# A change to a kernel

A Trainium2 kernel in raw Bass. Each change is traced through the code before it is run; then its result is given, and at the end why.

## The inputs

From the reference program:

~~~python
kernel_name = 'mk_recurrent_d2_jaxref_r4_5af280'
~~~

The reference program's inputs, by name, type and shape:

~~~text
L0_attn_x: float32 [2, 2048, 256]
L0_attn_W_Q: float32 [256, 256]
L0_attn_W_K: float32 [256, 256]
L0_attn_W_V: float32 [256, 256]
L0_attn_W_o: float32 [256, 256]
L0_ffn_centroids: float32 [8, 256]
L0_ffn_ln_g: float32 [8, 256]
L0_ffn_ln_b: float32 [8, 256]
L0_ffn_w1: float32 [8, 1024, 256]
L0_ffn_b1: float32 [8, 1024]
L0_ffn_w2: float32 [8, 256, 1024]
L0_ffn_b2: float32 [8, 256]
L1_attn_Wqkv: float32 [256, 768]
L1_attn_bqkv: float32 [768]
L1_attn_Wproj: float32 [256, 256]
L1_attn_bproj: float32 [256]
L1_ffn_norm_weight: float32 [256]
L1_ffn_gate_weight: bfloat16 [8, 256]
L1_ffn_gate_bias: bfloat16 [8]
L1_ffn_mlp1_weight: bfloat16 [8, 512, 256]
L1_ffn_mlp1_bias: bfloat16 [8, 512]
L1_ffn_mlp2_weight: bfloat16 [8, 256, 256]
L1_ffn_mlp2_bias: bfloat16 [8, 256]
~~~

## The kernel

This version passes the check below. Parts that the changes do not touch are left out, as marked.

~~~python
from contextlib import ExitStack
import numpy as np
import concourse.bass as bass
from concourse import mybir
F32 = mybir.dt.float32
BF16 = mybir.dt.bfloat16
I32 = mybir.dt.int32
U32 = mybir.dt.uint32
ALU = mybir.AluOpType
ACT = mybir.ActivationFunctionType
AX = mybir.AxisListType
P = 128
D = 256
KD = D // P
H = 16
DH = D // H
HG = 4
NG = H // HG
GW = HG * DH
S = 2048
NB = 2
TS = S // P
NT = NB * TS
NU = NG * NB
NE = 8
F0 = 1024
F1 = 256
EPS = 1e-5
SLOT0 = 40
SLOT1 = 72
CH = 512
CT = CH // P
NC = S // CH
NPART = 6
KR = NPART * DH
MR = 2
BIG = -1.0e30
C_ID, C_UP, C_MQ, C_MK, C_ONE, C_K128, C_SLOT, C_PICK = 0, 128, 256, 384, 512, 640, 704, 784
C_COLS = 792
def constant_table():
    t = np.zeros((P, C_COLS), np.float32)
    r = np.arange(P)
    t[:, C_ID:C_ID + P] = np.eye(P)
    t[:, C_UP:C_UP + P] = r[:, None] < r[None, :]
    t[:, C_MQ:C_MQ + P] = np.where(r[None, :] > r[:, None], BIG, 0)
    t[:, C_MK:C_MK + P] = np.where(r[:, None] > r[None, :], BIG, 0)
    t[:, C_ONE:C_ONE + P] = 1
    t[:, C_K128:C_K128 + 64] = 128 * np.arange(64)
    t[:, C_SLOT:C_SLOT + 80] = np.arange(80)
    t[:, C_PICK:C_PICK + NE] = NE - np.arange(NE)
    return t
def rotary_tables():
    inv = np.float32(1.0) / np.float32(10000.0) ** (np.arange(0, DH, 2, dtype=np.float32) / np.float32(DH))
    f = np.arange(S, dtype=np.float32)[:, None] * inv[None, :].astype(np.float32)
    lay = lambda a: np.ascontiguousarray(a.reshape(TS, P, DH // 2).transpose(1, 0, 2).reshape(P, -1))
    return lay(np.cos(f).astype(np.float32)), lay(np.sin(f).astype(np.float32))
class Core:
    def __init__(self, nc, stack):
        self.nc, self.stack, self.held = nc, stack, []
    def sb(self, name, shape, dt=F32, stack=None):
        return (stack or self.stack).enter_context(self.nc.sbuf_tensor(name, shape, dt))
    def ps(self, name, cols, dt=F32, stack=None):
        return (stack or self.stack).enter_context(self.nc.psum_tensor(name, [P, cols], dt))
    def sem(self, name):
        return self.stack.enter_context(self.nc.semaphore(name))
    def phase_sem(self, name):
        self.held.append(self.nc.alloc_semaphore(name))
        return self.held[-1]
    def end_phase(self):
        self.nc.clear_and_free_semaphores(self.held)
        self.held = []
        self.nc.all_engine_barrier()
    def dram(self, name, shape, dt=F32):
        return self.nc.dram_tensor(name, shape, dt).ap()
def bc(ap, axis, n):
    ap = ap.unsqueeze(axis)
    shape = list(ap.shape)
    shape[axis] = n
    return ap.to_broadcast(shape)
# ... lines 80 to 91 left out
        def _(sp):
            sp.dma_start(T.cst[:, :], T.cst_dram).then_inc(cst_in, 16)
        @block.gpsimd
        def _(pool):
            pool.memset(T.zero[:, :], 0.0).then_inc(zero_done, 1)
        @block.vector
        def _(dve):
            dve.wait_ge(cst_in, 16)
            dve.tensor_copy(T.idb[:, :], T.idf)
            dve.tensor_copy(T.mqb[:, :], T.cst[:, C_MQ:C_MQ + P])
            dve.tensor_copy(T.mkb[:, :], T.cst[:, C_MK:C_MK + P])
def merge_stats(dve, bs, mean, dif, var, merged, call):
    dve.tensor_tensor(mean, bs[:, :, 1], bs[:, :, 4], ALU.add).then_inc(merged, 1)
    dve.tensor_tensor(dif, bs[:, :, 1], bs[:, :, 4], ALU.subtract).then_inc(merged, 1)
    dve.tensor_tensor(var, bs[:, :, 2], bs[:, :, 5], ALU.add).then_inc(merged, 1)
    dve.wait_ge(merged, 6 * call + 3)
    dve.tensor_scalar(mean, mean, 0.5, None, ALU.mult).then_inc(merged, 1)
    dve.tensor_tensor(dif, dif, dif, ALU.mult).then_inc(merged, 1)
    dve.tensor_scalar(var, var, 1.0 / D, EPS, ALU.mult, ALU.add).then_inc(merged, 1)
    dve.wait_ge(merged, 6 * call + 6)
    return dve.scalar_tensor_tensor(var, dif, 0.25, var, ALU.mult, ALU.add)
def norm_project(core, T, L, x_dram, w_dram, X):
    nc = core.nc
    W3 = 3 * D
    NQ = 4
    TQ = NT // NQ
    NPAIR = NT // 2
    with ExitStack() as st:
# ... lines 120 to 155 left out
        if L:
# ... lines 157 to 172 left out
            squared = sem("squared")
        def pairs(eng, lo, hi, body):
            with eng.Fori(0, (hi - lo) // 2) as j:
                for v in range(2):
                    body(2 * j + (lo + v), v)
        def pipelined(eng, far, ahead, behind, upcoming, over):
# ... lines 179 to 181 left out
            for q in range(NQ):
                lo, hi = NPAIR // NQ * q, NPAIR // NQ * (q + 1)
                def body(p, v):
                    ahead(p + far, (v + far) % 2, q)
                    behind(p, v, q)
# ... lines 187 to 194 left out
        with nc.Block() as block:
# ... lines 196 to 251 left out
                def rows(k, q):
                    merge_stats(dve, quarter(bs[k], q), quarter(mean[k], q), quarter(dif[k], q),
                                quarter(var[k], q), merged, calls[0]).then_inc(var_ok[k], 1)
                    calls[0] += 1
                def invert(k, q):
                    dve.wait_ge(std_ok[k], q + 1)
                    dve.reciprocal(quarter(rstd[k], q), quarter(std[k], q)).then_inc(rstd_ok[k], 1)
                    dve.wait_ge(rstd_ok[k], q + 1)
                def upcoming(q):
                    if q == 0:
                        dve.wait_ge(x_in[0], 16)
                        for t in range(TQ):
                            dve.bn_stats(bs[0][:, t, :], X[:, t, :]).then_inc(stat, 1)
                    dve.wait_ge(stat, TQ * (q + 1))
                    rows(0, q)
                    invert(0, q)
                    if q + 1 < NQ:
                        dve.wait_ge(x_in[q + 1], 16)
                def second_norm(q):
                    invert(1, q)
                    dve.wait_ge(xn_out, 16 * (q + 1))
                    for t in range(TQ * q, TQ * q + TQ):
                        dve.tensor_scalar(X[:, t, :], X[:, t, :], mean[1][:, t:t + 1], rstd[1][:, t:t + 1],
                                          ALU.subtract, ALU.mult)
                def over(q):
                    if L == 0:
                        rows(1, q)
                        if q:
                            second_norm(q - 1)
                        if q == NQ - 1:
                            second_norm(q)
# ... lines 283 to 330 left out
            if L == 0:
                @block.gpsimd
                def _(pool):
                    for e in range(NE):
                        pool.wait_ge(xn_kept, NT // NE * e + 2)
                        pool.dma_start(T.w1[:, e, :, :], T.w1_dram[e].rearrange("(k p) f -> p k f", p=P))\
                            .then_inc(T.w1_in, 16)
                        pool.dma_start(T.w2[:, e, :, :], T.w2_dram[e].rearrange("(k p) d -> p k d", p=P))\
                            .then_inc(T.w2_in, 16)
                        lo, hi = (SLOT0 + 2) * e // NE, (SLOT0 + 2) * (e + 1) // NE
                        pool.dma_start(T.sorted_dram[0].rearrange("(s p) d -> p s d", p=P)[:, lo:hi, :],
                                       bc(T.zero[:, :], 1, hi - lo)).then_inc(T.cleared[0], 16)
            else:
                @block.gpsimd
# ... lines 345 to 371 left out
                def root(k, q):
                    act.wait_ge(var_ok[k], q + 1)
                    act.activation(std[k][:, TQ * q:TQ * q + TQ], var[k][:, TQ * q:TQ * q + TQ], ACT.Sqrt)\
                        .then_inc(std_ok[k], 1)
                def over(q):
                    if L == 0:
                        root(1, q)
                def copy_x(p, v, q):
                    for u in range(2):
                        n = 2 * p + u
                        act.wait_ge(transposed, n + 5)
                        act.wait_ge(projected, n + 1)
                        act.copy(xT[2 * v + u][:, :], psT[u][:, 0:D]).then_inc(xT_ready, 1)
# ... lines 385 to 401 left out
            def _(pe):
                pe.sem_inc(transposed, 4)
                pe.sem_inc(projected, 4)
                def turn(p, v, q):
                    for u in range(2):
                        n = 2 * p + u
                        pe.wait_ge(xn_ready, n + 1)
                        pe.wait_ge(xT_ready, n + 1)
                        for k in range(KD):
                            t = pe.transpose(psT[u][:, k * P:k * P + P], xs[2 * v + u][:, k * P:k * P + P],
                                             T.idf)
                        t.then_inc(transposed, 1)
# ... lines 414 to 432 left out
                pe.wait_ge(w_in, 16 if L else 32)
                pipelined(pe, 1, turn, project, lambda q: None, lambda q: None)
        core.end_phase()
def scores_of_layer1(core, T):
    nc = core.nc
    G = 4
    NGR = NT // G
# ... lines 440 to 464 left out
            def _(sp):
                sp.dma_start(nw[:, :], T.nw_dram.partition_broadcast(P)).then_inc(tab_in, 16)
                sp.dma_start(gw[:, :, :], T.gw_dram.rearrange("(k p) n -> p k n", p=P)).then_inc(tab_in, 16)
                sp.dma_start(gb[:, :], T.gb_dram.partition_broadcast(P)).then_inc(tab_in, 16)
# ... lines 469 to 488 left out
            def _(act):
                act.sem_inc(copied, 2)
                act.wait_ge(mean_ok, 1)
                act.activation(std[:, :], ms[:, :], ACT.Sqrt).then_inc(std_ok, 1)
                for g in range(NGR):
                    act.wait_ge(transposed, g + 1)
                    act.wait_ge(scored, g + 1)
                    act.copy(nT[g % 2][:, :], psT[g % 2][:, :]).then_inc(copied, 1)
# ... lines 497 to 520 left out
def route(core, T, L):
    nc = core.nc
    NCH = L + 1
    NV = NCH * NT
    NS = (SLOT1 if L else SLOT0) + 2
    with ExitStack() as st:
# ... lines 527 to 557 left out
        with nc.Block() as block:
            @block.vector
            def _(dve):
                done = [0]
                def then(ins):
                    done[0] += 1
                    ins.then_inc(step, 1)
                    dve.wait_ge(step, done[0])
# ... lines 566 to 597 left out
                then(dve.tensor_reduce(eidf[:, :], past[:, :, :], AX.X, ALU.add))
                then(dve.tensor_scalar(eidf[:, :], eidf[:, :], float(NE - 1), None, ALU.min))
                dve.tensor_copy(T.eid[:, 0:NS], eidf[:, :])
                then(dve.tensor_tensor(where[:, :, :], src[:, :, :], tot[:, :, :], ALU.subtract))
# ... lines 602 to 617 left out
            def _(act):
                if L:
                    act.wait_ge(differ, 1)
                    act.activation(ex[:, 1, :], ex[:, 0, :], ACT.Exp).then_inc(expd, 1)
            @block.tensor
            def _(pe):
                pe.wait_ge(onehot, 1)
                flat = oh[:, :, :].rearrange("p t e -> p (t e)")
                pe.matmul(psR[:, 0:NV * NE], T.cst[:, C_UP:C_UP + P], flat, start=True, stop=True)
                pe.matmul(psS[:, 0:NV * NE], T.cst[:, C_ONE:C_ONE + P], flat, start=True, stop=True)\
                    .then_inc(ranked, 1)
            if L == 0:
                @block.gpsimd
                def _(pool):
                    pool.wait_ge(placed, 1)
                    scatter(T, L, pool, scattered)
                    pool.wait_ge(scattered, 16 * NV)
        core.end_phase()
def scatter(T, L, pool, scattered):
    pool.wait_ge(T.cleared[L], 16 if L else 16 * NE)
    for v in range((L + 1) * NT):
        rows = T.nf[:, v % NT, :] if L else T.X[:, v, :]
        pool.indirect_dma_start(
            out=T.sorted_dram[L], out_offset=bass.IndirectOffsetOnAxis(ap=T.pos[:, v:v + 1], axis=0),
            in_=rows, in_offset=None).then_inc(scattered, 16)
def experts0(core, T):
    nc = core.nc
    with ExitStack() as st:
# ... lines 646 to 648 left out
        FC = F0 // P
# ... lines 650 to 677 left out
        NS = SLOT0
# ... lines 679 to 706 left out
                def bias1(s):
                    e = dve.value_load(T.eid[0:1, bass.ds(s, 1)], min_val=0, max_val=NE - 1)
                    dve.wait_ge(hidden, s + 3)
                    dve.wait_ge(h_turned, s + 1)
                    dve.tensor_tensor(h[:, :], psH[:, :], b1[:, bass.ds(e * F0, F0)], ALU.add)\
                        .then_inc(h_ready, 1)
                def bias2(s, u, k_out):
                    e = dve.value_load(T.eid[0:1, bass.ds(s, 1)], min_val=0, max_val=NE - 1)
                    dve.wait_ge(result, s + 2)
                    dve.wait_ge(y_out[u], k_out)
                    dve.tensor_tensor(y[u][:, :], psY[:, 0:D], b2[:, bass.ds(e * D, D)], ALU.add)\
                        .then_inc(y_ready, 1)
# ... lines 719 to 729 left out
                def affine(u, s):
                    e = act.value_load(T.eid[0:1, bass.ds(s, 1)], min_val=0, max_val=NE - 1)
                    act.wait_ge(x_turned, s + 3)
                    act.wait_ge(hidden, s + 1)
                    for k in range(KD):
                        a = act.activation(xT[u][:, k, :], psT[:, k * P:k * P + P], ACT.Identity,
                                           scale=gbf[:, bass.ds(e * 4 + k, 1)],
                                           bias=gbf[:, bass.ds(e * 4 + 2 + k, 1)])
                    a.then_inc(xT_ready, 1)
# ... lines 739 to 758 left out
                def turn_x(u, s, loads):
                    pe.wait_ge(x_in[u], 16 * loads)
                    pe.wait_ge(xT_ready, s + 1)
                    for k in range(KD):
                        t = pe.transpose(psT[:, k * P:k * P + P], xs[u][:, k * P:k * P + P], T.idf)
                    t.then_inc(x_turned, 1)
                def layer1(u, s):
                    e = pe.value_load(T.eid[0:1, bass.ds(s, 1)], min_val=0, max_val=NE - 1)
                    pe.wait_ge(xT_ready, s + 2)
                    pe.wait_ge(h_ready, s + 1)
                    for n in range(2):
                        for k in range(KD):
                            m = pe.matmul(psH[:, n * 512:n * 512 + 512], xT[u][:, k, :],
                                          w1f[:, bass.ds(e * (KD * F0) + k * F0 + n * 512, 512)],
                                          start=(k == 0), stop=(k == KD - 1))
                    m.then_inc(hidden, 1)
# ... lines 775 to 796 left out
def experts1(core, T):
    nc = core.nc
    with ExitStack() as st:
# ... lines 800 to 802 left out
        W = 2 * F1
        NPT = 3
        NP = SLOT1 // 2
        KF = F1 // P
# ... lines 807 to 847 left out
        pair_of = lambda ap, n: ap[n] if isinstance(n, int) else ap[bass.ds(n, 1)].rearrange("n p s d -> (n p) s d")
        def over_pairs(eng, lo, hi, body):
            with eng.Fori(0, (hi - lo) // 2) as q:
                for v in range(2):
                    body(2 * q + (lo + v), (lo + v) % 2)
        def uses(n, u):
            return 8 * (n - u)
        with nc.Block() as block:
            @block.sync
# ... lines 857 to 865 left out
                def load(n, u):
                    sp.wait_ge(x_turned, n + 1)
                    sp.dma_start(xs[u][:, :, :], pair_of(xd, n)).then_inc(x_in[u], 16)
# ... lines 869 to 873 left out
            def _(pool):
                pool.memset(row[:, :], 0.0).then_inc(row_ok, 1)
                pool.wait_ge(row_ok, 1)
                pool.memset(row[0:1, :], 1.0).then_inc(row_ok, 1)
            @block.vector
            def _(dve):
                dve.sem_inc(clipped, 1)
                pair = psP[:, :].rearrange("p (s f) -> p s f", s=2)
                def activate(n, u):
                    def then(ins, k):
                        ins.then_inc(step, 1)
                        dve.wait_ge(step, 5 * n + k)
                    dve.wait_ge(hidden, n + 3)
                    dve.tensor_scalar(g[:, :, :], pair[:, :, 0:F1], 7.0, None, ALU.min).then_inc(g_ready, 1)
                    dve.tensor_scalar(lin[:, :, :], pair[:, :, F1:W], 7.0, -7.0, ALU.min, ALU.max)\
                        .then_inc(clipped, 1)
                    dve.wait_ge(sig_ready, n + 1)
# ... lines 891 to 901 left out
            def _(act):
# ... lines 903 to 906 left out
                def copy_x(n, u):
                    act.wait_ge(x_turned, n + 3)
                    act.wait_ge(hidden, n + 1)
                    act.copy(xT[u][:, :, :, :].rearrange("p s k t -> p (s k t)"), psX[u][:, 0:2 * D])\
                        .then_inc(xT_ready, 1)
                def sigmoid(n):
                    act.wait_ge(g_ready, n + 1)
                    act.activation(sg[:, :, :], g[:, :, :], ACT.Sigmoid, scale=1.702).then_inc(sig_ready, 1)
                def copy_a(n):
                    act.wait_ge(a_turned, n + 3)
                    act.wait_ge(result, n + 1)
                    act.copy(aT[:, :, :], psA[:, :].rearrange("p (s c) -> p s c", s=2)[:, :, 0:NPT * F1])\
                        .then_inc(aT_ready, 1)
                def copy_y(n, u):
                    act.wait_ge(result, n + 2)
                    act.wait_ge(y_out[u], uses(n, u) + 16)
                    act.copy(y[u][:, :, :].rearrange("p s d -> p (s d)"), psY[u][:, :]).then_inc(y_ready, 1)
                def store_y(n, u):
                    act.wait_ge(y_ready, n + 3)
                    act.dma_start(pair_of(yd, n), y[u][:, :, :]).then_inc(y_out[u], 16)
# ... lines 927 to 931 left out
                copy_a(0)
                def body(n, u):
                    copy_x(n + 2, u)
                    sigmoid(n + 1)
                    copy_y(n - 1, 1 - u)
                    copy_a(n)
                    store_y(n - 1, 1 - u)
                over_pairs(act, 1, NP - 1, body)
                copy_y(NP - 2, 0)
                copy_a(NP - 1)
# ... lines 942 to 945 left out
            def _(pe):
# ... lines 947 to 954 left out
                def turn_x(n, u):
                    pe.wait_ge(x_in[u], uses(n, u) + 16)
                    pe.wait_ge(xT_ready, n + 1)
                    for s in range(2):
                        for k in range(KD):
                            c = (s * KD + k) * P
                            t = pe.transpose(psX[u][:, c:c + P], xs[u][:, s, k * P:k * P + P], T.idb[:, :])
                    t.then_inc(x_turned, 1)
                def layer1(n, u):
                    es = [expert(2 * n + s) for s in range(2)]
                    pe.wait_ge(xT_ready, n + 3)
                    pe.wait_ge(clipped, n + 1)
                    for s, e in enumerate(es):
                        for k in range(KD):
                            pe.matmul(psP[:, s * W:s * W + W], xT[u][:, s, k, :],
                                      w1f[:, bass.ds(e * (KD * W) + k * W, W)], start=(k == 0), stop=False)
                        m = pe.matmul(psP[:, s * W:s * W + W], row[:, :], b1h[:, bass.ds(e * W, W)],
                                      start=False, stop=True)
                    m.then_inc(hidden, 1)
                def turn_a(n, u):
                    pe.wait_ge(split, n + 1)
                    pe.wait_ge(aT_ready, n + 1)
                    for s in range(2):
                        for a in range(NPT):
                            for k in range(KF):
                                c = s * 1024 + a * F1 + k * P
                                t = pe.transpose(psA[:, c:c + P], parts[u][:, a, s, k * P:k * P + P], T.idb[:, :])
                    t.then_inc(a_turned, 1)
                def layer2(n, u):
                    es = [expert(2 * n + s) for s in range(2)]
                    pe.wait_ge(aT_ready, n + 2)
                    pe.wait_ge(y_ready, n + 1)
                    for s, e in enumerate(es):
                        dst = psY[u][:, s * D:s * D + D]
                        for a in range(NPT):
                            for k in range(KF):
                                c = a * F1 + k * P
                                pe.matmul(dst, aT[:, s, c:c + P], w2f[:, bass.ds(e * (KF * D) + k * D, D)],
                                          start=(a == 0 and k == 0), stop=False)
                        m = pe.matmul(dst, row[:, :], b2h[:, bass.ds(e * D, D)], start=False, stop=True)
                    m.then_inc(result, 1)
# ... lines 996 to 1000 left out
                turn_a(0, 0)
                def body(n, u):
                    layer1(n + 1, 1 - u)
                    turn_x(n + 2, u)
                    layer2(n - 1, 1 - u)
                    turn_a(n, u)
                over_pairs(pe, 1, NP - 1, body)
                layer2(NP - 2, 0)
                turn_a(NP - 1, 1)
                layer2(NP - 1, 1)
        core.end_phase()
def combine(core, T, L, O, x_dram, w_dram, out_dram):
    nc = core.nc
    NPAIR = NT // 2
    with ExitStack() as st:
# ... lines 1016 to 1021 left out
        RY = 4
# ... lines 1023 to 1054 left out
        uses = lambda p, v: 8 * (p - v)
        def over_pairs(eng, body):
            with eng.Fori(0, NPAIR // RY - 1) as j:
                for v in range(RY):
                    body(RY * j + v, v, RY)
            for p in range(NPAIR - RY, NPAIR):
                body(p, p % RY, NPAIR - 1 - p)
        with nc.Block() as block:
            @block.sync
            def _(sp):
# ... lines 1065 to 1069 left out
                def load(p, w4):
                    sp.wait_ge(added, p + 1)
                    sp.dma_start(x[w4][:, :, :], pair(x_dram, p)).then_inc(x_in[w4], 16)
                    sp.wait_ge(mixed, p + 1)
                    sp.dma_start(xn[w4][:, :, :], pair(T.xn_dram, p)).then_inc(x_in[w4], 16)
                def body(p, w4, left):
                    v = w4 % 2
                    sp.wait_ge(added, p + RY + 1)
                    sp.dma_start(pair(out_dram, p), r[v][:, :, :]).then_inc(out[v], 16)
                    if left >= RY:
                        load(p + RY, w4)
                for p in range(RY):
                    load(p, p)
                over_pairs(sp, body)
                for v in range(2):
                    sp.wait_ge(out[v], 16 * (NPAIR // 2 + 1))
            @block.gpsimd
            def _(pool):
                for t in range(NT):
                    p, u = t // 2, t % 2
                    pool.wait_ge(mixed, p + 1)
                    for c in range(L + 1):
                        k = c * NT + t
                        pool.indirect_dma_start(
                            out=(yb if c else ya)[p % RY][:, u, :], out_offset=None, in_=T.result_dram[L],
                            in_offset=bass.IndirectOffsetOnAxis(ap=T.pos[:, k:k + 1], axis=0))\
                            .then_inc(y_in[p % RY], 16)
            @block.vector
            def _(dve):
# ... lines 1099 to 1101 left out
                NSTEP = 3 if L else 2
# ... lines 1103 to 1105 left out
                    def then(ins, k):
                        ins.then_inc(step, 1)
                        if k:
                            dve.wait_ge(step, NSTEP * p + k)
# ... lines 1110 to 1134 left out
                def finish(p, w4):
# ... lines 1136 to 1149 left out
                    dve.tensor_tensor(r[v][:, :, :], s1[v][:, :, :], x[w4][:, :, :], ALU.add).then_inc(added, 1)
                def body(p, w4, left):
                    v = w4 % 2
                    if left >= 1:
                        mix(p + 1, (w4 + 1) % RY)
                    finish(p, w4)
# ... lines 1156 to 1161 left out
                mix(0, 0)
                over_pairs(dve, body)
            @block.scalar
            def _(act):
# ... lines 1166 to 1170 left out
                def stage(p, v):
                    act.wait_ge(turned, p + 1)
                    src = O[:, :, :, :].rearrange("p g t c -> p g (t c)")[:, :, bass.ds(p * (2 * GW), 2 * GW)]
                    act.activation(os_[v][:, :, :].rearrange("p t (g c) -> p g t c", g=NG),
                                   src.rearrange("p g (t c) -> p g t c", t=2), ACT.Copy).then_inc(staged, 1)
                def ahead(p, v):
                    act.wait_ge(turned, p + 3)
                    act.wait_ge(product, p + 1)
                    act.copy(oT[v][:, :, :].rearrange("p t d -> p (t d)"), psT[v][:, :]).then_inc(oT_ready, 1)
                    act.wait_ge(mixed, p + RY + 1)
                    act.wait_ge(added, p + RY - 1)
                    act.activation(g[v][:, :, :], fo[v][:, :, :], ACT.Silu).then_inc(gated, 1)
                def body(p, w4, left):
                    v = w4 % 2
                    if left >= 2:
                        stage(p + 2, v)
                    if left >= 1:
                        ahead(p + 1, 1 - v)
                stage(0, 0)
                stage(1, 1)
                ahead(0, 0)
                over_pairs(act, body)
            @block.tensor
            def _(pe):
                pe.sem_inc(turned, 2)
                pe.sem_inc(product, 2)
                pe.wait_ge(w_in, 32 if L else 16)
                def turn(p, v):
                    pe.wait_ge(staged, p + 1)
                    pe.wait_ge(oT_ready, p + 1)
                    for t in range(2):
                        for k in range(KD):
                            c = (t * KD + k) * P
                            m = pe.transpose(psT[v][:, c:c + P], os_[v][:, t, k * P:k * P + P], T.idf)
                    m.then_inc(turned, 1)
                def body(p, w4, left):
                    v = w4 % 2
                    if left >= 1:
                        turn(p + 1, 1 - v)
                    pe.wait_ge(oT_ready, p + 3)
                    pe.wait_ge(biased, p + 1)
                    for t in range(2):
                        for k in range(KD):
                            m = pe.matmul(psS[v][:, t * D:t * D + D], oT[v][:, t, k * P:k * P + P], w[:, k, :],
                                          start=(k == 0), stop=(k == KD - 1))
                    m.then_inc(product, 1)
                turn(0, 0)
                over_pairs(pe, body)
        core.end_phase()
def unit_maxima():
    return [(c, i4, h, kc) for c in range(NC) for i4 in range(CT) for h in range(HG) for kc in range(c + 1)]
def piece_tiles(c, i4, h, kc):
    return min(CT, CT * (c - kc) + i4 + 1)
PIECES = unit_maxima()
NPIECE = len(PIECES)
NSCORE = sum(CT * (c + 1) * HG for c in range(NC))
NGROUP = NSCORE // HG
AHEAD = [n for n in range(NPIECE) if sum(piece_tiles(*p) for p in PIECES[:n]) >= HG * 58][0]
RING = 3
PSTRIDE = -(-NPIECE // RING) * RING
piece_count = lambda k: PSTRIDE - NPIECE + 1 if k == NPIECE - 1 else 1
def chunk_end(c):
    return sum(p[0] <= c for p in PIECES)
def group_number(c, j):
    return CT * c * (c + 1) // 2 + j
def maxima_steps(which, lo, hi):
    out = []
    for n in range(lo, hi):
        out.append(("max", which) + (n,) + PIECES[n])
        if n + 1 == chunk_end(PIECES[n][0]):
            out.append(("negate", which, PIECES[n][0]))
    return out
def attention_plan(kind):
    turns = [("turn", 1, b % 2, b // 2 % HG, b // (2 * HG)) for b in range(4 * HG)]
    if kind == "first":
        out = list(turns)
        for s in maxima_steps(1, 0, AHEAD):
            out.append(s)
            if s[0] == "negate":
                out += [("lift", 1, s[2], 0), ("lift", 1, s[2], 1)]
        return out
    scores = [("score", 0, c, j, h) for c in range(NC) for j in range(CT * (c + 1)) for h in range(HG)]
    tiles = [min(CT, CT * (s[2] + 1) - s[3]) for s in scores]
    at = [sum(tiles[:n]) for n in range(NSCORE + 1)]
    beside = [[] for _ in scores]
    def spread(steps, lo, hi):
        weight = [piece_tiles(*s[3:]) if s[0] == "max" else 0 if s[0] == "negate" else 1 for s in steps]
        total, gone = sum(weight), 0
        for s, w in zip(steps, weight):
            where = lo + (hi - lo) * gone / total
            slot = max(n for n in range(NSCORE) if at[n] <= where)
            beside[slot].append(s)
            if s[0] == "negate":
                beside[slot + 3].append(("lift", s[1], s[2], 0))
                beside[slot + 5].append(("lift", s[1], s[2], 1))
            gone += w
    spread(maxima_steps(0, AHEAD, NPIECE), 0, HG * 70)
    if kind != "tail":
        spread(turns, HG * 3, HG * 64)
        spread(maxima_steps(1, 0, AHEAD), HG * 71, HG * 133)
    places = [(), (3,), (1, 3), (1, 3, 3), (1, 3, 3, 4), (0, 1, 3, 3, 4), (0, 1, 2, 3, 3, 4)]
    plan = []
    for n in range(0, NSCORE, HG):
        _, _, c, j, _ = scores[n]
        others = [x for b in beside[n:n + HG] for x in b]
        place = places[len(others)] if len(others) < len(places) else \
            [(HG + 1) * k // len(others) for k in range(len(others))]
        for h in range(HG):
            plan.append(scores[n + h])
            plan += [x for x, p in zip(others, place) if p == h]
        if j:
            plan.append(("value", 0, c, j - 1))
        elif c:
            plan += [("value", 0, c - 1, CT * c - 1), ("take", 0, c - 1)]
        elif kind != "head":
            plan += [("value", -1, NC - 1, CT * NC - 1), ("take", -1, NC - 1)]
        plan += [x for x, p in zip(others, place) if p == HG]
        if j == 2 and (c or kind != "head"):
            plan.append(("finish", 0, c - 1) if c else ("finish", -1, NC - 1))
    if kind == "tail":
        plan += [("value", 0, NC - 1, CT * NC - 1), ("take", 0, NC - 1), ("finish", 0, NC - 1)]
    return plan
class Plan:
    def __init__(self, kind):
        self.steps, self.bank = [], 0
        self.last_use = {}
        for s in attention_plan(kind):
            self.steps.append((s, self.bank))
            if s[0] == "turn":
                self.last_use["turn"] = self.bank
            if s[0] == "lift":
                self.last_use["lift", s[1], s[2]] = self.bank
            self.bank += s[0] in ("turn", "lift", "finish")
def attention(core, T, L, O):
    nc = core.nc
    first, head, body, tail = (Plan(k) for k in ("first", "head", "body", "tail"))
    with ExitStack() as st:
        sb = lambda n, s, d=F32: core.sb(f"s{L}_{n}", s, d, st)
        ps = lambda n, c, d=F32: core.ps(f"s{L}_{n}", c, d, st)
        sem = lambda n: core.phase_sem(f"s{L}_{n}")
        raw = [sb(f"raw{u}", [P, TS, 3 * GW]) for u in range(2)]
        rest = sb("rest", [P, TS, GW])
        qst = sb("qst", [P, TS, HG, NPART, DH], BF16)
        kst = sb("kst", [P, TS, HG, KR + MR], BF16)
        va = [sb(f"va{u}", [P, TS, HG, 32]) for u in range(2)]
        qT = [sb(f"qT{u}", [P, HG, S], BF16) for u in range(2)]
        kT = [sb(f"kT{u}", [P, HG, S], BF16) for u in range(2)]
        NPB = 8
        pr = [sb(f"pr{i}", [P, CH]) for i in range(NPB)]
        piece = sb("piece", [P, CT, HG, NC])
        nm = sb("nm", [P, CT, HG])
        nmp = sb("nmp", [P, CT, HG, MR], BF16)
        osb = sb("osb", [P, CH])
        rcp = sb("rcp", [P, CT, HG])
        psM = [ps(f"psM{i}", CH) for i in range(RING)]
        psS = [ps(f"psS{i}", CH) for i in range(RING)]
        psV = ps("psV", CH)
        psX = ps("psX", 512)
        psXb = psX[:, :].bitcast(BF16)
        loaded = [sem(f"loaded{u}") for u in range(2)]
        pad_ok = sem("pad_ok")
        passed = sem("passed")
        split = sem("split")
        parts_ready = sem("parts_ready")
        staged = sem("staged")
        stacks_used = sem("stacks_used")
        bank_full = sem("bank_full")
        bank_free = sem("bank_free")
        rowscores = sem("rowscores")
        reduced = sem("reduced")
        row_max = sem("row_max")
        max_split = sem("max_split")
        scored = sem("scored")
        exped = sem("exped")
        valued = sem("valued")
        taken = sem("taken")
        rcp_ok = sem("rcp_ok")
        scattered = sem("scattered")
        O2 = O[:, :, :, :].rearrange("p n t c -> p (n t c)")
        qd = T.qkv.rearrange("n p t c -> n p (t c)")
        def segments(eng, emit):
            emit(first, -1, 1, 0, None)
            emit(head, 0, 0, first.bank, first)
            base = first.bank + head.bank
            with eng.Fori(0, NU // 2 - 1) as i:
                emit(body, 2 * i + 1, 1, 2 * body.bank * i + base, head)
                emit(body, 2 * i + 2, 0, 2 * body.bank * i + base + body.bank, body)
            emit(tail, NU - 1, 1, base + (NU - 2) * body.bank, body)
        def lifted(plan, before, c, bank0):
            if ("lift", 0, c) in plan.last_use:
                return bank0 + plan.last_use["lift", 0, c] + 2
            return bank0 - (before.bank - before.last_use["lift", 1, c]) + 2
        for c in range(NC):
            key = ("lift", 1, c)
            if key in head.last_use:
                assert head.bank - head.last_use[key] == body.bank - body.last_use[key]
        def first_col(c, j):
            return max(0, j - CT * c) * P
        def split_unit(eng, u, m, passed=None):
            q = raw[u][:, :, 0:GW].rearrange("p t (h d) -> p t h d", h=HG)
            k = raw[u][:, :, GW:2 * GW].rearrange("p t (h d) -> p t h d", h=HG)
            r = rest[:, :, :].rearrange("p t (h d) -> p t h d", h=HG)
            Q = lambda s: qst[:, :, :, s, :]
            K = lambda s: kst[:, :, :, s * DH:(s + 1) * DH]
            done = [0]
            def then(ins):
                done[0] += 1
                ins.then_inc(split, 1)
                eng.wait_ge(split, 8 * m + done[0])
                if passed is not None:
                    eng.sem_inc(passed, 1)
            then(eng.tensor_copy(Q(0), q))
            eng.tensor_copy(Q(1), Q(0))
            eng.tensor_copy(Q(3), Q(0))
            then(eng.tensor_tensor(r, q, Q(0), ALU.subtract))
            then(eng.tensor_copy(Q(2), r))
            eng.tensor_copy(Q(4), Q(2))
            then(eng.tensor_tensor(Q(5), r, Q(2), ALU.subtract))
            then(eng.tensor_copy(K(0), k))
            eng.tensor_copy(K(2), K(0))
            eng.tensor_copy(K(5), K(0))
            then(eng.tensor_tensor(r, k, K(0), ALU.subtract))
            then(eng.tensor_copy(K(1), r))
            eng.tensor_copy(K(4), K(1))
            then(eng.tensor_tensor(K(3), r, K(1), ALU.subtract))
        with nc.Block() as block:
            @block.sync
            def _(sp):
                for m in range(2):
                    sp.wait_ge(staged, m + 1)
                    sp.dma_start(raw[m][:, :, :].rearrange("p t c -> p (t c)"), qd[m]).then_inc(loaded[m], 16)
                with sp.Fori(1, NU // 2) as i:
                    for u in range(2):
                        m = 2 * i + u
                        sp.wait_ge(staged, m + 1)
                        sp.dma_start(raw[u][:, :, :].rearrange("p t c -> p (t c)"),
                                     qd[bass.ds(m, 1)].rearrange("n p c -> (n p) c")).then_inc(loaded[u], 16)
            @block.gpsimd
            def _(pool):
# ... lines 1410 to 1417 left out
                def stage(i):
                    for u in range(2):
# ... lines 1420 to 1422 left out
                        pool.sem_inc(passed, 1)
                        if isinstance(i, int) and u == 0:
                            pool.wait_ge(parts_ready, 1)
                            pool.tensor_copy(va[u][:, :, :, 0:DH],
# ... lines 1427 to 1438 left out
                if L:
                    scatter(T, L, pool, scattered)
                else:
                    pool.dma_start(T.sorted_dram[1].rearrange("(s p) d -> p s d", p=P),
                                   bc(T.zero[:, 0:D // 2].bitcast(BF16), 1, SLOT1 + 2)).then_inc(T.cleared[1], 16)
                with pool.Fori(1, NU // 2) as i:
                    stage(i)
                if L:
                    pool.wait_ge(scattered, 16 * 2 * NT)
            @block.tensor
            def _(pe):
                pe.sem_inc(stacks_used, 1)
                pe.sem_inc(valued, 2)
                pe.wait_ge(pad_ok, 5)
                def emit(plan, n, u, bank0, before):
                    for step, bank in plan.steps:
                        kind, which = step[0], step[1]
                        par = (u + which) % 2
                        m = n + which
                        if kind == "turn":
                            _, _, isk, h, lo = step
                            if (isk, h, lo) == (0, 0, 0):
                                pe.wait_ge(parts_ready, m + 1)
                            pe.wait_ge(bank_free, bank0 + bank + 1)
                            rows = KR + MR if isk else KR
                            for t in range(8):
                                src = kst[:, 8 * lo + t, h, :] if isk else \
                                    qst[:, 8 * lo + t, h, :, :].rearrange("p s d -> p (s d)")
                                x = pe.transpose(psXb[0:rows, t * P:t * P + P], src, T.idb[:, :])
                            x.then_inc(bank_full, 1)
                            if bank == plan.last_use["turn"]:
                                pe.wait_ge(bank_full, bank0 + bank + 1)
                                pe.sem_inc(stacks_used, 1)
                        elif kind == "max":
                            _, _, k, c, i4, h, kc = step
                            if which and k == 0:
                                pe.wait_ge(bank_free, bank0 + plan.last_use["turn"] + 2)
                            pe.wait_ge(reduced, PSTRIDE * m + k + 1)
                            i = CT * c + i4
                            w = P * piece_tiles(c, i4, h, kc)
                            x = pe.matmul(psM[k % RING][:, 0:w], qT[par][0:KR, h, i * P:i * P + P],
                                          kT[par][0:KR, h, kc * CH:kc * CH + w], start=True, stop=(kc < c))
                            if kc == c:
                                x = pe.matmul(psM[k % RING][:, w - P:w], T.idb[:, :], T.mqb[:, :],
                                              start=False, stop=True)
                            x.then_inc(rowscores, piece_count(k))
                        elif kind == "lift":
                            _, _, c, pair = step
                            if pair == 0:
                                pe.wait_ge(max_split, NC * m + c + 1)
                            pe.wait_ge(bank_free, bank0 + bank + 1)
                            for hh in range(2):
                                for i4 in range(CT):
                                    x = pe.transpose(psXb[KR:KR + MR, hh * CH + i4 * P:hh * CH + i4 * P + P],
                                                     nmp[:, i4, 2 * pair + hh, :], T.idb[:, :])
                            x.then_inc(bank_full, 1)
                        elif kind == "score":
                            _, _, c, j, h = step
                            k = HG * group_number(c, j) + h
                            if j == 0 and h == 0:
                                pe.wait_ge(bank_free, lifted(plan, before, c, bank0))
                            pe.wait_ge(exped, NSCORE * m + (k + 1 if k else RING))
                            dst = psS[k % RING]
                            a = first_col(c, j)
                            diag = j >= CT * c
                            x = pe.matmul(dst[:, a:CH], kT[par][0:KR + MR, h, j * P:j * P + P],
                                          qT[par][0:KR + MR, h, c * CH + a:c * CH + CH],
# ... lines 1506 to 1509 left out
                            x.then_inc(scored, 1)
                        elif kind == "value":
                            _, _, c, j = step
                            g = group_number(c, j)
                            pe.wait_ge(exped, NSCORE * m + HG * (g + 1) + RING)
                            if j == 0:
                                pe.wait_ge(taken, NC * m + c + 1)
                                if c == 0:
                                    pe.wait_ge(staged, m + 3)
                            a = first_col(c, j)
                            for h in range(HG):
                                x = pe.matmul(psV[32 * h:32 * h + 32, a:CH], va[par][:, j, h, :],
                                              pr[(HG * g + h) % NPB][:, a:CH],
                                              start=(j == 0), stop=(j == CT * c + CT - 1))
                            x.then_inc(valued, 1)
                        elif kind == "finish":
                            _, _, c = step
                            pe.wait_ge(taken, NC * m + c + 2)
                            pe.wait_ge(bank_free, bank0 + bank + 1)
                            for i4 in range(CT):
                                x = pe.transpose(psX[:, i4 * P:i4 * P + P], osb[:, i4 * P:i4 * P + P], T.idf)
                            x.then_inc(bank_full, 1)
                segments(pe, emit)
            @block.scalar
            def _(act):
                act.sem_inc(exped, RING)
                def emit(plan, n, u, bank0, before):
                    for step, bank in plan.steps:
                        kind, which = step[0], step[1]
                        par = (u + which) % 2
                        m = n + which
                        if kind == "turn":
                            _, _, isk, h, lo = step
                            act.wait_ge(bank_full, bank0 + bank + 1)
                            rows = KR + MR if isk else KR
                            dst = kT[par] if isk else qT[par]
                            act.copy(dst[0:rows, h, lo * 1024:lo * 1024 + 1024], psXb[0:rows, 0:1024])\
                                .then_inc(bank_free, 1)
                        elif kind == "score":
                            _, _, c, j, h = step
                            g = group_number(c, j)
# ... lines 1551 to 1559 left out
            def _(dve):
                dve.sem_inc(bank_free, 1)
                dve.sem_inc(reduced, RING)
                dve.sem_inc(taken, 1)
                dve.wait_ge(loaded[0], 16)
                split_unit(dve, 0, 0)
                dve.sem_inc(parts_ready, 1)
                def emit(plan, n, u, bank0, before):
                    for step, bank in plan.steps:
                        kind, which = step[0], step[1]
                        par = (u + which) % 2
                        m = n + which
                        if kind == "max":
                            _, _, k, c, i4, h, kc = step
                            dve.wait_ge(rowscores, PSTRIDE * m + k + 1)
                            w = P * piece_tiles(c, i4, h, kc)
                            dve.tensor_reduce(piece[:, i4, h, kc:kc + 1], psM[k % RING][:, 0:w], AX.X, ALU.max,
                                              negate=True).then_inc(reduced, piece_count(k))
                        elif kind == "negate":
                            _, _, c = step
                            g = NC * m + c
                            dve.wait_ge(reduced, PSTRIDE * m + chunk_end(c) + RING)
                            dve.tensor_reduce(nm[:, :, :], piece[:, :, :, 0:c + 1], AX.X, ALU.min)\
                                .then_inc(row_max, 1)
                            dve.wait_ge(row_max, 2 * g + 1)
                            dve.tensor_copy(nmp[:, :, :, 0], nm[:, :, :]).then_inc(row_max, 1)
                            dve.wait_ge(row_max, 2 * g + 2)
                            dve.tensor_tensor(nmp[:, :, :, 1], nm[:, :, :], nmp[:, :, :, 0], ALU.subtract)\
                                .then_inc(max_split, 1)
                        elif kind == "lift":
                            _, _, c, pair = step
                            dve.wait_ge(bank_full, bank0 + bank + 1)
                            dve.tensor_copy(qT[par][KR:KR + MR, 2 * pair:2 * pair + 2, c * CH:c * CH + CH],
                                            psXb[KR:KR + MR, :].rearrange("p (h q) -> p h q", h=2))\
                                .then_inc(bank_free, 1)
                        elif kind == "take":
                            _, _, c = step
                            dve.wait_ge(valued, NGROUP * m + group_number(c, CT * (c + 1)) + 2)
                            dve.tensor_copy(osb[:, :], psV[:, :]).then_inc(taken, 1)
                        elif kind == "finish":
                            _, _, c = step
                            dve.wait_ge(bank_full, bank0 + bank + 1)
                            view = psX[:, :].rearrange("p (t h w) -> p t h w", t=CT, h=HG)
                            dve.reciprocal(rcp[:, :, :], view[:, :, :, DH]).then_inc(rcp_ok, 1)
                            dve.wait_ge(rcp_ok, NC * m + c + 1)
                            dst = O2[:, bass.ds(m * (TS * GW) + c * CT * GW, CT * GW)]
                            dve.tensor_tensor(dst.rearrange("p (t h d) -> p t h d", t=CT, h=HG),
                                              view[:, :, :, 0:DH], bc(rcp[:, :, :], 3, DH), ALU.mult)\
                                .then_inc(bank_free, 1)
                segments(dve, emit)
        core.end_phase()
def build(nc, ins, out):
    with ExitStack() as stack:
# ... lines 1613 to 1642 left out
        with ExitStack() as st:
            O = core.sb("O0", [P, NG, NT, GW], F32, st)
            attention(core, T, 0, O)
            combine(core, T, 0, O, ins["x"], ins["wo0"], x1_dram)
        with ExitStack() as st:
# ... lines 1648 to 1654 left out
            O = core.sb("O1", [P, NG, NT, GW], F32, st)
# ... lines 1656 to 1658 left out
def kernel(**inputs):
# ... lines 1660 to 1664 left out
    def grouped(q, k, v):
        parts = [_np.reshape(m, m.shape[:-1] + (NG, GW)) for m in (q, k, v)]
        return _np.ascontiguousarray(_np.stack(parts, axis=-2).reshape(q.shape[:-1] + (3 * D,)))
    wq1 = a["L1_attn_Wqkv"]
    bq1 = a["L1_attn_bqkv"]
# ... lines 1670 to 1698 left out
    for name, v in arrays.items():
        v = _np.ascontiguousarray(v)
        feed["in_" + name] = v
        ins[name] = nc.dram_tensor("in_" + name, v.shape, _mybir.dt.from_np(v.dtype), kind="ExternalInput").ap()
    out = nc.dram_tensor("out", (NT * P, D), _mybir.dt.from_np(_np.dtype("float32")), kind="ExternalOutput").ap()
    build(nc, ins, out)
    r = _run(nc, [feed], core_ids=[0])
    return r.results[0]["out"].reshape(NB, S, D)
~~~

## The check

Each version is built for the chip and then run in the instruction-level simulator with its race detector on. The run must end, and the outputs must be finite and agree with the reference within bounds. A version can fail by a data race, a semaphore race, a deadlock, NaN or inf, wrong values, a read of memory that it has not written, or a refusal by the build. The simulator fills memory that was never written with NaN and refuses most reads of bytes that still belong to an earlier tile.

## Change 1, to the kernel above

~~~diff
--- before.py
+++ after.py
@@ -1243,12 +1243,14 @@
 def attention_plan(kind):
     turns = [("turn", 1, b % 2, b // 2 % HG, b // (2 * HG)) for b in range(4 * HG)]
     if kind == "first":
-        out = list(turns)
-        for s in maxima_steps(1, 0, AHEAD):
-            out.append(s)
-            if s[0] == "negate":
-                out += [("lift", 1, s[2], 0), ("lift", 1, s[2], 1)]
-        return out
+        early, late = turns[:2 * HG], turns[2 * HG:]
+        pieces = maxima_steps(1, 0, chunk_end(0))
+        every = len(pieces) // len(late)
+        for n, s in enumerate(pieces):
+            early.append(s)
+            if n % every == 0 and late:
+                early.append(late.pop(0))
+        return early + late + [("lift", 1, 0, 0), ("lift", 1, 0, 1)]
     scores = [("score", 0, c, j, h) for c in range(NC) for j in range(CT * (c + 1)) for h in range(HG)]
     tiles = [min(CT, CT * (s[2] + 1) - s[3]) for s in scores]
     at = [sum(tiles[:n]) for n in range(NSCORE + 1)]
@@ -1264,7 +1266,12 @@
                 beside[slot + 3].append(("lift", s[1], s[2], 0))
                 beside[slot + 5].append(("lift", s[1], s[2], 1))
             gone += w
-    spread(maxima_steps(0, AHEAD, NPIECE), 0, HG * 70)
+    if kind == "head":
+        for c in range(1, NC):
+            begin = lambda c: HG * CT * c * (c + 1) // 2
+            spread(maxima_steps(0, chunk_end(c - 1), chunk_end(c)), at[begin(c - 1)], at[begin(c) - 6])
+    else:
+        spread(maxima_steps(0, AHEAD, NPIECE), 0, HG * 70)
     if kind != "tail":
         spread(turns, HG * 3, HG * 64)
         spread(maxima_steps(1, 0, AHEAD), HG * 71, HG * 133)
@@ -1297,7 +1304,7 @@
         for s in attention_plan(kind):
             self.steps.append((s, self.bank))
             if s[0] == "turn":
-                self.last_use["turn"] = self.bank
+                self.last_use["turn", s[4]] = self.bank
             if s[0] == "lift":
                 self.last_use["lift", s[1], s[2]] = self.bank
             self.bank += s[0] in ("turn", "lift", "finish")
@@ -1466,13 +1473,15 @@
                                     qst[:, 8 * lo + t, h, :, :].rearrange("p s d -> p (s d)")
                                 x = pe.transpose(psXb[0:rows, t * P:t * P + P], src, T.idb[:, :])
                             x.then_inc(bank_full, 1)
-                            if bank == plan.last_use["turn"]:
+                            if bank == plan.last_use["turn", 1]:
                                 pe.wait_ge(bank_full, bank0 + bank + 1)
                                 pe.sem_inc(stacks_used, 1)
                         elif kind == "max":
                             _, _, k, c, i4, h, kc = step
-                            if which and k == 0:
-                                pe.wait_ge(bank_free, bank0 + plan.last_use["turn"] + 2)
+                            for lo in range(2):
+                                if k == chunk_end(2 * lo - 1) and ("turn", lo) in plan.last_use \
+                                        and plan.last_use["turn", lo] < bank:
+                                    pe.wait_ge(bank_free, bank0 + plan.last_use["turn", lo] + 2)
                             pe.wait_ge(reduced, PSTRIDE * m + k + 1)
                             i = CT * c + i4
                             w = P * piece_tiles(c, i4, h, kc)
~~~

### Trace

1. Hunks in order.
   - Hunk 1, kind "first": the order of the turn, max, negate and lift steps of unit 0. It touches banks of `psXb`, `psM`, `piece`, `nmp`, and the rows of `qT`/`kT`.
   - Hunk 2, kind "head": which=0 maxima get one `spread` per chunk c=1..3. Other kinds keep the old call. It touches `rowscores`, `reduced`, `row_max`, `max_split`.
   - Hunk 3: `last_use` is keyed `("turn", lo)`.
   - Hunk 4: the `stacks_used` test reads `("turn", 1)`. The PE max step waits on `bank_free` at k == `chunk_end(-1)` or `chunk_end(1)`.

2. Constants. NC=4, CT=4, HG=4. Chunk c has 16(c+1) pieces, so `chunk_end` gives 0 for -1, then 16, 48, 96, 160. NPIECE=160 and PSTRIDE=162. `piece_count` is 1, except 162-160+1=3 for k=159. Piece weights per chunk are 40, 104, 168, 232. AHEAD is the first n with weight sum at least 232. Chunks 0 and 1 give 144. In chunk 2, i4=0 adds 36, i4=1 adds 40, then 11 for one head and 4 for the next kc, so AHEAD = 48+12+12+3+1 = 76.

3. Hunk 1 by hand. `early` is turns b=0..7 (all lo=0, banks 0..7), and `late` is b=8..15 (lo=1). `pieces` is 16 maxima plus a negate, 17 steps, so `every` = 17//8 = 2. Late turns follow n=0,2,...,14, eight of them, in banks 8..15. The negate is n=16, then lifts take banks 16 and 17, so `first.bank`=18. Does piece 0 read untransposed columns? Its columns lie within 0..511, written by lo=0 turns. At k=0, lo=0 the test 7 < 8 holds and the PE waits `bank_free` for 0+7+2=9: the initial 1 plus eight ACT copies. That closes the read. The turn of bank 8 separately waits for 9.

4. Could `stacks_used` fire early? `if bank == plan.last_use["turn", 1]` is bank 15 in "first", the last turn, with `pe.wait_ge(bank_full, bank0 + bank + 1)` ahead of the increment. In head, do all lo=1 turns follow the lo=0 ones? `turns` is spread in order, so yes. The `stacks_used` test looks the key up only inside a turn step, and the max step first tests `("turn", lo) in plan.last_use`, so the tail plan, with no turns, never raises a KeyError.

5. Head, first scores. `lifted` for c=0: head has no `("lift",0,0)`, so it yields 18-(18-17)+2=19, which is the initial 1 plus banks 0..17. PE passes this at the first score. Pieces k=16.. then read `qT` columns below 1024 and `kT` likewise, and k=48.. read beyond 1024. All of these were copied in banks 0..15, so the wait for 19 covers them. At k=48 which=0 the new wait is skipped because head's last lo=1 turn bank is later, and no wait is needed.

6. Do head's chunk lifts come before their scores? `begin(c)` is 0, 16, 48, 96. The negate of chunk c has where = `at[begin(c) - 6]`, so slot begin(c)-6; lifts go to begin(c)-3 and begin(c)-1. Both lie in the four-score group ending at begin(c)-1, and every entry of a group is emitted before the next group's scores. `lifted` then finds `("lift",0,c)` in head's own table. The order holds.

7. Do the which=0 and which=1 maxima still stay apart in head? The replaced call ended at HG*70 = 280 tiles, while `spread(maxima_steps(1, 0, AHEAD), HG*71, HG*133)` starts at 284. New end for chunk 3: `at[90]`. Scores of chunk 2 are indices 48..95 and `at[48]`=40+104=144. Key tiles j=0..8 weigh 4 each: 9*4*4=144, so `at[84]`=288. j=9 weighs 3: `at[88]`=300. Two scores of j=10 weigh 2 each: `at[90]`=304. So chunk 3 of unit 0 is spread over 144..304, past 284.

8. Exact slots. Step `("max",1,0,...)` has where=284. `at[83]`=284 and `at[84]`=288, so slot 83. Step `("max",0,159,...)` has weight min(4,4)=4, gone=228, where = 144+160*228/232 = 301.2. `at[88]`=300 and `at[89]`=302, so slot 88. Slot 83 is in group 80..83 and slot 88 in group 88..91. Groups are emitted in order, so piece 0 of unit 1 precedes piece 159 of unit 0 in both the PE and DVE streams. A few further unit 0 pieces (about 6, weight 24) fall at slots 84..88 as well.

9. What does that order do to the semaphores? In head n=0, so m=0 for which=0 and m=1 for which=1. PE at unit 1 piece 0: `pe.wait_ge(reduced, PSTRIDE * m + k + 1)` = 162+0+1 = 163. `reduced` is raised only by `dve.sem_inc(reduced, RING)` (3) and by the reduction of each piece. If every unit 0 piece except 159 were reduced it would stand at 3+159=162, still below 163. Piece 159 brings the extra 3, but its matmul is behind this wait in the PE's own stream.

10. Can DVE supply the count another way? At unit 1 piece 0 it executes `dve.wait_ge(rowscores, PSTRIDE * m + k + 1)`, again 163, while `rowscores` comes only from PE max matmuls and has no initial credit. About 153 pieces have been issued then. DVE is blocked on PE, and PE on `reduced`. The cycle does not depend on timing.

11. Could a build check stop it earlier? The assertion compares banks remaining after unit 1 lifts. Chunk 0's unit 1 negate is at 284+248*40/232=326.8, slot 99, with lifts at 102 and 104, after the unit 0 chunk 3 lifts at 93 and 95. Later bank users are the same finishes and chunk 1 lifts in head and body, so the assertion holds. The indices slot+5 stay within range.

12. Could another failure come before slot 83? The new head negates have g=1,2,3 after g=0 in "first". `row_max` waits 2g+1 and `max_split` waits c+1 follow that order. The negate for chunk 1 waits `reduced` for 48+3=51, which is 3+48, met by reductions ahead of it on DVE. `psM` reuse keeps the k-3 wait. No earlier unordered access appears. The exp, `leave` and pool stage lines are partly left out, and the diff leaves them unchanged.

13. Forecast. The certain fault is in layer 0's head segment: unit 1 piece 0 waits for `reduced` 163 while at most 162 is reachable without a piece queued behind it. PE and DVE stop for ever, on every schedule. The reordered prologue and turn waits are sound. A deadlock is expected.

Verdict before the run: it deadlocks (chance of passing: 3 in 100).

### Result

The version deadlocked.

~~~text
DeadlockException: Deadlock detected!
simulate(): machine quiescent with 52 timeline(s) still parked — deadlock:
  core 0 I-11995: parked on SemWait { wait: SyncWait { sync_type: semaphore, id: 116, ant_name: Some("s0_rowscores"), wait_mode: sem_ge_imm, wait_value: Some(163), wait_reg: None }, receive_overhead_ns: 7 }
  core 0 I-2721: parked on SemWait { wait: SyncWait { sync_type: semaphore, id: 122, ant_name: Some("s0_valued"), wait_mode: sem_ge_reg, wait_value: None, wait_reg: Some("Pool_tmp_2718") }, receive_overhead_ns: 8 }
  core 0 I-30698: parked on SemWait { wait: SyncWait { sync_type: semaphore, id: 112, ant_name: Some("s0_staged"), wait_mode: sem_ge_reg, wait_value: None, wait_reg: Some("SP_tmp_2574") }, receive_overhead_ns: 0 }
[cut]
~~~

## Trying a fix

Steps 7 to 10 found this. The message's wait on s0_rowscores for 163 is step 10's DVE wait at unit 1 piece 0; the message is cut. Unit 0 must finish before unit 1 starts at HG*71, so the repair caps the new spread's end.

~~~diff
--- before.py
+++ after.py
@@ -1270,5 +1270,5 @@
         for c in range(1, NC):
             begin = lambda c: HG * CT * c * (c + 1) // 2
-            spread(maxima_steps(0, chunk_end(c - 1), chunk_end(c)), at[begin(c - 1)], at[begin(c) - 6])
+            spread(maxima_steps(0, chunk_end(c - 1), chunk_end(c)), at[begin(c - 1)], min(at[begin(c) - 6], HG * 70))
     else:
         spread(maxima_steps(0, AHEAD, NPIECE), 0, HG * 70)
~~~

Chunk 3 now spreads over 144 to 280. Piece 159 falls at slot 81, its negate at slot 82 and the lifts at 85 and 87, while unit 1 starts at slot 83. After piece 159, `reduced` stands at 165, so 163 is met. Chunks 1 and 2 end earlier and are unchanged. Chunk 3's lifts still precede score 96, and the bank distances in the assertion hold. The remaining risk is a second fault in the left-out lines or the reordered prologue. Chance of passing: 90 in 100.

The patched version passed the check.

The pass confirms that capping chunk 3's end at `HG * 70` removes the deadlock and that no second fault shows in the simulator; the patched version was not run on a chip. The patch cures the fault and keeps the new prologue and the spread per chunk. It gives up the last 24 tiles of chunk 3's range, 280 to 304. Both layers use this plan, so the line mends both.

## Why change 1 failed

Both counters run on from unit to unit: `PSTRIDE * m + k + 1` assumes that all of unit 0's pieces precede unit 1's in the plan, which PE and DVE both follow. The rule comes from the code. Before the change every plan that starts unit 1's maxima beside unit 0's ended the latter at `HG * 70`=280. A chip would hang too, since the cycle lies in the instruction streams (not run there).

The trace in hindsight. Steps 7 to 10 decided it. Step 8, "about 6, weight 24": besides piece 159 there are 4 further pieces in slots 84 to 88, weight 16. Step 10, "About 153 pieces have been issued": it is 155, pieces 0 to 154. Step 11, "284+248*40/232=326.8": unit 1's pieces 0 to 75 weigh 235, giving 326.2, still slot 99. That the run reached simulation bears out step 11 on the assertion. Step 12 left the exp, `leave` and stage lines open; the patched version passed with them unchanged.

To carry over. When a static plan interleaves two units whose waits count on one running semaphore, recompute the last slot of the earlier unit and the first slot of the later one after moving either range; if they cross, both engines can wait on increments queued behind them.
